# A change to a kernel

A Trainium2 kernel in Tile. Each change is traced through the code before it is run; then its result is given, and at the end why.

## The inputs

From the reference program:

~~~python
kernel_name = 'mk_conv_preact_d2_conv_nhwc128_18a271'
~~~

The reference program's inputs, by name, type and shape:

~~~text
x: float32 [4, 48, 48, 128]
L0_conv_in_proj_w: float32 [512, 128]
L0_conv_conv_w: float32 [256, 1, 3, 3]
L0_conv_conv_b: float32 [256]
L0_conv_x_proj_w: float32 [4, 40, 256]
L0_conv_dt_proj_w: float32 [4, 256, 8]
L0_conv_dt_proj_b: float32 [4, 256]
L0_conv_A_logs: float32 [1024, 16]
L0_conv_Ds: float32 [1024]
L0_conv_norm_g: float32 [256]
L0_conv_norm_b: float32 [256]
L0_conv_out_proj_w: float32 [128, 256]
L1_conv_wK: float32 [2, 1, 32, 16, 16, 2]
L1_conv_wKs: float32 [32, 1]
L1_conv_bKs: float32 [32]
L1_conv_wQ: float32 [2, 1, 32, 16, 16, 2]
L1_conv_wQs: float32 [32, 1]
L1_conv_bQs: float32 [32]
L1_conv_wV: float32 [2, 1, 32, 16, 16, 2]
L1_conv_wVs: float32 [32, 1]
L1_conv_bVs: float32 [32]
L1_conv_wP: float32 [2, 32, 1, 32, 32, 2]
L1_conv_wPs: float32 [1, 32]
L1_conv_bPs: float32 [1]
L1_conv_wM0: float32 [2, 1, 1, 32, 32, 2]
L1_conv_wM0s: float32 [1, 1]
L1_conv_bM0s: float32 [1]
L1_conv_wM1: float32 [2, 1, 1, 32, 32, 2]
L1_conv_wM1s: float32 [1, 1]
L1_conv_bM1s: float32 [1]
L1_conv_norm_g: float32 [6]
L1_conv_norm_b: float32 [6]
~~~

## The kernel

This version passes the check below. Parts that the changes do not touch are left out, as marked.

~~~python
import math
from collections import deque
from contextlib import ExitStack
from functools import partial
import concourse.bass as bass
import concourse.tile as tile
from concourse import mybir
from concourse._compat import with_exitstack
F32 = mybir.dt.float32
BF16 = mybir.dt.bfloat16
AF = mybir.ActivationFunctionType
ALU = mybir.AluOpType
AX = mybir.AxisListType
PSUM = bass.MemoryType.PSUM
DRAM = bass.MemoryType.DRAM
B, T, H, W = 4, 48, 48, 128
BT = B * T
# ... lines 18 to 23 left out
NX = 112
BANK = 512
NH = 32
LC = 480
# ... lines 28 to 32 left out
class _OrderedEngine:
    def __init__(self, tc, engine):
        self._tc, self._engine = tc, engine
    def __getattr__(self, op):
# ... lines 37 to 52 stand in the diff
    ps_y = ctx.enter_context(tc.tile_pool(name="l0_psy", bufs=1, space=PSUM))
    dram = ctx.enter_context(tc.tile_pool(name="l0_dram", bufs=8, space=DRAM))
    def load_x(b, name):
        x = one.tile([128, 1, L], F32, tag="x", name=f"{name}{b}")
# ... lines 57 to 60 left out
    ident = const.tile([128, 128], F32, name="ident")
    nc.sync.dma_start(ident, io["c_ident"])
    gmat = const.tile([128, 128], F32, name="gmat")
# ... lines 64 to 106 left out
    eps = const.tile([128, 1], F32, name="eps")
# ... lines 108 to 113 left out
    def side(name):
# ... lines 115 to 134 left out
        st = small.tile([128, 6, 6], F32, tag="st", name=f"st{b}")
# ... lines 136 to 139 left out
        mv = small.tile([128, 2], F32, tag="mv", name=f"mv{b}")
        on.vector.bn_aggr(mv, st)
        aff = small.tile([128, 2], F32, tag="aff", name=f"aff{b}")
# ... lines 143 to 145 left out
        pw = side(f"pw{b}")
# ... lines 147 to 155 left out
    def project_in(b, f, x, made, pad, s, n):
        r0, nr = s // H, n // H
# ... lines 158 to 162 left out
        on.scalar.activation(
# ... lines 164 to 166 left out
            bias=made["wb"][:, f : f + 1],
        )
    def convolve(b, f, cdiag, pad, xc, s, n):
        ends = (1, 3, 5, 7, 8) if b < 2 else (1, 2, 3, 4, 5, 6, 8)
        r0, nr = s // H, n // H
# ... lines 172 to 209 left out
    def front(b, made):
# ... lines 211 to 214 left out
        for f in range(NF):
# ... lines 216 to 219 left out
            yield FREE
            for s, n in CHUNKS:
                yield from project_in(b, f, x, made, pad, s, n)
                yield FREE
            for s, n in CHUNKS:
                yield from convolve(b, f, cdiag, pad, xc, s, n)
                yield FREE
        for f in range(NF):
            on.scalar.activation(xc[:, f], xc[:, f], AF.Silu)
# ... lines 229 to 235 stand in the diff
        for i, n in enumerate(("c_FH", "c_FHI", "c_IH")):
            nc.sync.dma_start(m[i], io[n])
        for n in range(2):
            for c in range(2):
                for i in range(2):
                    nc.sync.dma_start(w[i * 48 : (i + 1) * 48, n, c], io[f"wM{n}"][c])
        on.gpsimd.tensor_scalar(not_0, ident[0:96, 0:1], -1.0, 1.0, ALU.mult, ALU.add)
        on.gpsimd.tensor_sub(not_0, not_0, ident[0:96, 48:49])
        yield FREE
# ... lines 245 to 279 left out
    def project_chunk(c, w_dt, xc):
        k, s, n = c.k, c.s, c.n
        src = at(xc, k, s, n)
# ... lines 283 to 294 left out
        for q in range(2):
            on.tensor.matmul(px[0:NX, 0:n], less[:, q], c.bs[:, 0:n], start=False, stop=True, skip_group_check=True)
            yield
            rows = slice(64 + 32 * q, NX)
# ... lines 299 to 331 left out
        ws = one.tile([128, (T + 2) * (H + 2)], F32, tag="pad", name=f"ws{t}")
        z = ws[:, 0 : NF * LC].rearrange("p (f n) -> p f n", f=NF)
        rs, xo = ws[:, NF * LC : (NF + 1) * LC], ws[:, (NF + 1) * LC : (NF + 2) * LC]
        pm = side(f"pm{t}")
# ... lines 336 to 341 left out
        pv = side(f"pv{t}")
# ... lines 343 to 364 left out
        pr = side(f"pr{t}")
# ... lines 366 to 374 left out
    das = [ps_a.tile([128, 2 * BANK], F32, name=f"da{j}") for j in range(2)]
    for da in das:
# ... lines 377 to 403 left out
    def spread(u):
        c, i, n = u.c, u.i, u.c.n
        if i == N - 1:
            done[0] = c.number + 1
        if i % 4 == POOLS:
            return
        u.pb = ps_b.tile([128, 512], F32, tag="pb", name=f"pb{c.t}_{i}")
        on.tensor.matmul(
            u.pb[:, 0:n], pick[:, i : i + 1].to_broadcast([NX, 128]), c.bs[:, 0:n], start=True, stop=True
        )
# ... lines 414 to 421 left out
        u.da = das[i % 2]
# ... lines 423 to 477 left out
    WAIT, FREE = object(), object()
    current = [None]
    done = [0]
    later, backs = deque(), deque()
    def piece():
        for gen in [current[0]] if current[0] else list(later):
# ... lines 484 to 489 left out
    def drain(gen):
        while gen in later:
# ... lines 492 to 516 left out
        gen = project(c.b, c.k, directions[j], c.im["xc"])
# ... lines 518 to 522 left out
    first = directions[0]
# ... lines 524 to 560 left out
    for _ in range(len(window)):
# ... lines 562 to 566 left out
def group_affine(nc, pool, psum, gmat, eps, mean, var, scale, shift, n, name):
    pm = psum.tile([128, 512], F32, tag="pp", name=f"gm_{name}")
    mc = pool.tile([128, n], F32, tag="gmc", name=f"gmc_{name}")
    nc.vector.tensor_copy(mc, mean)
    nc.tensor.matmul(pm[:, 0:n], gmat, mc, start=True, stop=True)
    gm = pool.tile([128, n], F32, tag="gm", name=f"gmean_{name}")
    nc.vector.tensor_copy(gm, pm[:, 0:n])
    d = pool.tile([128, n], F32, tag="gd", name=f"gd_{name}")
    nc.vector.tensor_sub(d, mc, gm)
    nc.vector.tensor_mul(d, d, d)
    nc.vector.tensor_add(d, d, var)
    pv = psum.tile([128, 512], F32, tag="pp", name=f"gv_{name}")
    nc.tensor.matmul(pv[:, 0:n], gmat, d, start=True, stop=True)
    sd = pool.tile([128, n], F32, tag="gs", name=f"gs_{name}")
    nc.scalar.activation(sd, pv[:, 0:n], AF.Sqrt, bias=eps)
    nc.vector.reciprocal(scale, sd)
    nc.vector.tensor_mul(shift, gm, scale)
    nc.vector.tensor_scalar_mul(shift, shift, -1.0)
@with_exitstack
def layer1(ctx, tc, io, x1_dram, out):
# ... lines 587 to 593 stand in the diff
    on = Ordered(tc)
    img = ctx.enter_context(tc.tile_pool(name="l1_img", bufs=1))
    dmas = [nc.sync, nc.scalar]
    def load(name, shape, src, eng=nc.sync):
        t = const.tile(shape, F32, name=name)
        eng.dma_start(t, src)
        return t
    def everywhere(name, src, n):
        return load(name, [128, n], src.partition_broadcast(128), nc.scalar)
    xa = img.tile([128, H, BT], F32, name="xa")
    ident = load("ident1", [128, 128], io["c_ident"])
    fh = load("fh", [96, 96], io["c_FH"])
    x_in = [imgs.tile([128, 2, H, T], F32, tag=f"p{p}", name=f"x_in{p}") for p in range(2)]
    for b in range(B):
        for s, n in CHUNKS if b == B - 1 else [(0, L)]:
            h = slice(s // T, (s + n) // T)
            nc.sync.dma_start(x_in[b // 2][:, b % 2, h], x1_dram[b][:, h])
    gmat = load("gmat1", [128, 128], io["c_group"])
    fw = load("fw", [128, 66], io["c_FW"])
    eps = const.tile([128, 1], F32, name="eps1")
    nc.gpsimd.memset(eps, 1e-5)
    mean_m = const.tile([128, 32], F32, name="mean_m")
    nc.gpsimd.memset(mean_m, 1.0 / (H * W))
    over_h = const.tile([H, H], F32, name="over_h")
# ... lines 618 to 627 stand in the diff
    turn = [0]
    def evacuate(dst, src):
        turn[0] += 1
        if turn[0] % 2:
# ... lines 632 to 768 stand in the diff
    zp = ctx.enter_context(tc.tile_pool(name="l1_z", bufs=1))
    mid = ctx.enter_context(ExitStack())
    pm = mid.enter_context(tc.tile_pool(name="l1_mid", bufs=1))
    attn_c = pm.tile([128, B, 4, 3, 64], F32, name="attn_c")
    dxt = dram.tile([B, 4, T, 3 * NC], F32, name="dxt")
    early = ctx.enter_context(ExitStack())
    pe = early.enter_context(tc.tile_pool(name="l1_early", bufs=1))
    qs = pe.tile([128, 4, 3, B, 64], F32, name="qs")
    nc.gpsimd.memset(qs, 0.0)
    ks = pe.tile([128, 4, 3, B, T], F32, name="ks")
# ... lines 779 to 785 left out
    def prepare():
        for t in (sel_q, sel_q0, sel_k, sel_k0, sel_a, sel_b, one_q, one_k):
            nc.gpsimd.memset(t, 0.0)
        nc.gpsimd.memset(ones_t, 1.0)
        nc.gpsimd.memset(one_q[:, 8:9], 1.0)
        nc.gpsimd.memset(one_k[:, 7:9], 1.0)
        def pick(dst, n, part, moves):
            for o, y, m in moves:
                nc.gpsimd.tensor_copy(dst[:, n, o : o + m], fh[:, part * 48 + y : part * 48 + y + m])
        low, high, rb, ra = (0, 0, 8), (8, 36, 12), 32, 8
        gen_q = [low, high, (20, rb, 4), (24, rb, 4), (28, ra, 4)]
        gen_k = [low, high, (20, rb, 4), (24, ra, 4), (28, rb, 4)]
        zero_q = [(0, 1, 7), (12, rb, 4), (16, rb, 4), (20, ra, 4), (24, ra, 4)]
        zero_k = [(0, 1, 7), (12, rb, 4), (16, ra, 4), (20, rb, 4), (24, ra, 4)]
        for part in range(2):
            pick(sel_q, 1 + part, part, gen_q)
            pick(sel_k, 2 - part, part, gen_k)
            pick(sel_q0, 1 + part, part, zero_q)
            pick(sel_k0, 2 - part, part, zero_k)
            pick(sel_a, part, part, [(0, 0, 12), (12, 36, 12)])
            pick(sel_b, part, part, [(24, ra, 4)])
        pick(sel_q0, 1, 0, [(7, 0, 1), (9, 36, 1)])
        pick(sel_q0, 1, 1, [(10, 36, 1)])
        pick(sel_k0, 2, 0, [(7, 0, 1), (8, 0, 1), (9, 36, 1), (10, 36, 1)])
        pick(sel_k0, 1, 1, [(9, 36, 1), (10, 36, 1)])
        for t in (sel_q, sel_q0, sel_k, sel_k0):
            nc.gpsimd.tensor_add(t[:, 0], t[:, 1], t[:, 2])
    def products():
# ... lines 814 to 818 left out
        with ExitStack() as pw:
            q1 = pw.enter_context(tc.tile_pool(name="l1_v1", bufs=1))
            ps_t = pw.enter_context(tc.tile_pool(name="l1_vt", bufs=2, space=PSUM))
            n_row = q1.tile([1, 2, 2, 128], F32, name="n_row")
            n_col = q1.tile([128, 2, 2], F32, name="n_col")
# ... lines 824 to 828 left out
            pn = ps_t.tile([128, 512], F32, tag="tr", name="pn")
            for side in range(2):
                for z in range(2):
                    for k in range(4):
                        zero = z and k == 0
                        for o, e in counts[side][int(zero)]:
                            nc.gpsimd.memset(n_row[:, side, z, 32 * k + o : 32 * k + e], 2.0 if zero else 1.0)
# ... lines 836 to 877 stand in the diff
            on.vector.tensor_scalar(g_qk[:, 2], gi, -1.0, None, ALU.mult)
            g0 = g_qk[0:32, :, 0]
            on.vector.tensor_scalar(g0, g0, 0.25, None, ALU.mult)
            sp = q1.tile([1, 2, 4, NH], F32, name="sp")
            for side, n in enumerate(("Q", "K")):
                nc.sync.dma_start(sp[:, side, 0], io["w" + n][0][0:1])
                nc.sync.dma_start(sp[:, side, 1], io["b" + n + "s"][None, :])
                for c in range(2):
                    nc.sync.dma_start(sp[:, side, 2 + c], io["w" + n][c][12:13])
# ... lines 887 to 898 left out
                on.vector.tensor_sub(u[:, i, 1], u[:, i, 1], u[:, i, 0])
                nc.sync.dma_start(g_qk[7 + i : 8 + i, :, 0], u[:, i])
    pair_t = []
    with ExitStack() as ph:
# ... lines 903 to 947 stand in the diff
                pt = psum.tile([128, 512], F32, tag="mm", name=f"pxn{p}_{q}")
                for i in range(4):
                    nc.tensor.transpose(
                        pt[0:96, i * 128 : (i + 1) * 128], xa[:, q + i, p * 96 : p * 96 + 96], ident
# ... lines 952 to 958 left out
        for j in range(4):
            for dst, sel, sel0, one in ((qs, sel_q, sel_q0, one_q), (ks, sel_k, sel_k0, one_k)):
                for n in range(3):
                    p = psum.tile([128, 512], F32, tag="mm", name=f"psel{j}_{n}")
                    for k in range(4):
                        first = j == 0 and k == 0
# ... lines 965 to 971 left out
                    pv = p[:, 0:BT].rearrange("p (b t) -> p b t", t=T)
                    nc.scalar.copy(dst[:, j, n, :, 0:T], pv)
        for j in range(4):
            for c in range(2):
                p = psum.tile([128, 512], F32, tag="mm", name=f"pplain{j}_{c}")
                for k in range(4):
                    kx = 4 * j + k
                    o = p[32 * k : 32 * k + 32, 0:BT]
                    nc.tensor.matmul(o, sel_a[:, c], a2[:, 16 + kx], start=True, stop=(kx == 0))
                    if kx:
# ... lines 982 to 988 stand in the diff
        for b in range(B):
            bs = slice(b * T, (b + 1) * T)
            p = psum.tile([128, 512], F32, tag="mm", name=f"ps0_{b}")
# ... lines 992 to 996 left out
            nc.scalar.copy(s0[:, b], p[0:T, 0:T])
    with ExitStack() as ph:
        p2 = ph.enter_context(tc.tile_pool(name="l1_p2", bufs=2))
        pf = ph.enter_context(tc.tile_pool(name="l1_pf", bufs=5))
# ... lines 1001 to 1028 left out
        for pair in range(2):
            sc = ps_1.tile([128, 4, 512], F32, tag="sc", name=f"sc{pair}")
            for jn in range(12):
# ... lines 1032 to 1035 left out
                for b in range(2):
                    f.append(pf.tile(shape, F32, tag="f", name=f"f{pair}_{jn}_{b}"))
# ... lines 1038 to 1062 left out
            for g in range(4):
                t = f"{pair}_{g}"
                v = sc[:, g, 0 : 8 * T].rearrange("p (h s) -> p h s", s=T)
                shape = [128, 8, T]
                mx = p2.tile([128, 8], F32, tag="mx", name=f"mx{t}")
                nc.vector.tensor_reduce(mx, v, AX.X, ALU.max)
                s = p2.tile(shape, F32, tag="s", name=f"s{t}")
                nc.vector.tensor_sub(s, v, mx[:, :, None].to_broadcast(shape))
                nc.scalar.activation(s, s, AF.Exp, scale=scale)
                sm = p2.tile([128, 8], F32, tag="sm", name=f"sm{t}")
                nc.vector.tensor_reduce(sm, s, AX.X, ALU.add)
                nc.vector.reciprocal(sm, sm)
                sn = p2.tile([128, 3, 8, 16], F32, tag="sn", name=f"sn{t}")
                nc.vector.tensor_mul(
                    sn.rearrange("t q h r -> t h q r"),
                    s.rearrange("t h (q r) -> t h q r", r=16),
                    sm[:, :, None, None].to_broadcast([128, 8, 3, 16]),
                )
                p = pst.tile([128, 512], F32, tag="tr", name=f"pat{t}")
                for q in range(3):
                    nc.tensor.transpose(
                        p[:, q * 128 : (q + 1) * 128], sn[:, q].rearrange("t h r -> t (h r)"), ident
                    )
                nc.scalar.copy(
                    attn_c[:, 2 * pair : 2 * pair + 2, g],
                    p[:, 0:384].rearrange("p (q b t) -> p b q t", b=2, t=64),
                )
        for _ in beside:
            pass
# ... lines 1092 to 1094 left out
    with ExitStack() as ph:
        p1 = ph.enter_context(tc.tile_pool(name="l1_q1", bufs=1))
        p2 = ph.enter_context(tc.tile_pool(name="l1_q2", bufs=2))
        pg = ph.enter_context(tc.tile_pool(name="l1_qg", bufs=4))
        ps_t = ph.enter_context(tc.tile_pool(name="l1_qt", bufs=1, space=PSUM))
        ps_g = ph.enter_context(tc.tile_pool(name="l1_qp", bufs=2, space=PSUM))
# ... lines 1101 to 1112 stand in the diff
            e = p1.tile([128, 3, 3 * T], F32, tag=f"e_w{g}", name=f"e_w{g}")
            nc.gpsimd.memset(e, 0.0)
            nc.vector.tensor_scalar(e[:, :, T : 2 * T], mask, wpv[:, 0, g : g + 1], None, ALU.mult)
            e_w.append(e)
        for pair in range(2):
            p = ps_t.tile([128, 512], F32, tag="tr", name=f"pa0{pair}")
# ... lines 1119 to 1130 left out
            nc.scalar.copy(a0_bd[:, pair], p[0:96, 0:96])
        for pair in range(2):
            for k in range(4):
                acc = [ps_y.tile([128, 512], F32, tag=f"acc{c}", name=f"acc{pair}_{k}_{c}") for c in range(3)]
                gr = []
# ... lines 1136 to 1155 stand in the diff
                        nc.scalar.copy(gp[:, :, 0:NC], r[:, 0:2])
                        v = p2.tile([128, 2, 2, NC], F32, tag="v", name=f"v{t}")
                        nc.vector.tensor_mul(
                            v, gp[:, None, :, 0:NC].to_broadcast([128, 2, 2, NC]), x[:, :, 0:2]
                        )
                        v3 = p2.tile([128, 2, NC], F32, tag="v3", name=f"v3{t}")
                        nc.gpsimd.tensor_mul(v3, r[:, 2:3].to_broadcast([128, 2, NC]), x[:, :, 2])
                        first, last = (q == 0 and g == 0), (q == 2 and g == 3)
# ... lines 1164 to 1175 left out
                a1, a2, a3 = (v[:, 0:NC].rearrange("p (k y) -> p k y", y=48) for v in (s1, acc[1], acc[2]))
# ... lines 1177 to 1180 left out
                    p = ps_t.tile([128, 512], F32, tag="tr", name=f"pz{pair}_{k}_{k4}")
# ... lines 1182 to 1191 left out
    psum = ctx.enter_context(tc.tile_pool(name="l1_ps", bufs=6, space=PSUM))
    psst = ctx.enter_context(tc.tile_pool(name="l1_pss2", bufs=1, space=PSUM))
    work = ctx.enter_context(tc.tile_pool(name="l1_work", bufs=3))
    vec = ctx.enter_context(tc.tile_pool(name="l1_vec", bufs=1))
# ... lines 1196 to 1203 left out
    P = 96
    QB = 4
# ... lines 1206 to 1222 left out
    one1 = vec.tile([1, 1], F32, name="one1")
# ... lines 1224 to 1227 left out
    ga, gb, c0, cm, b15, gw0, w11, w2 = (cst[:, i : i + 1] for i in range(8))
# ... lines 1229 to 1241 left out
    class Strand:
# ... lines 1243 to 1248 left out
            return psum.tile([128, 512], F32, tag="mm", name=f"{name}_{self.p}")
# ... lines 1250 to 1255 left out
        def sums(self, parts):
            for g, lhs, src, first, last in parts:
                on.tensor.matmul(
                    self.st[32 * g : 32 * g + 32, 0 : QB * P], lhs, src, start=first, stop=last, skip_group_check=True
                )
# ... lines 1261 to 1269 left out
        def rsqrt(self, name, v, bias, scale=1.0):
# ... lines 1271 to 1286 left out
        def load_a2(self, name):
            nonlocal a2_all
            if a2_all is None:
                a2_all = zp.tile([96, 2, 33, P], F32, tag="z96", name="a2_m")
            self.a2 = a2_all[:, self.p, 0:32]
            da = self.da.rearrange("(c k) h t -> c h k t", c=2)
            for k0 in range(0, 32, 8):
                for c in range(2):
                    nc.sync.dma_start(self.a2[48 * c : 48 * c + 48, k0 : k0 + 8], da[c, :, k0 : k0 + 8])
                yield
        def along_h(self, name, fill, more=None, beside=None):
            self.de = dram.tile([2, H, 32, P], F32, name=f"de_{name}_{self.p}")
            self.wait = []
            for k in range(0, 32, 4):
# ... lines 1301 to 1304 left out
                if len(self.wait) > 1:
                    self.sums(self.wait.pop(0))
# ... lines 1307 to 1398 left out
        def p2(self):
# ... lines 1400 to 1404 left out
            def more(e, k0):
                n = k0 // 8
                t = self.product(e, None, k0, "sqe0")
                self.wait.append([(2 * (n % 2) + i, one_s[0:96], t[i], n < 2, n >= 2) for i in range(2)])
# ... lines 1409 to 1462 left out
        def p4(self):
# ... lines 1464 to 1467 left out
            def more(e, k0):
                ts = [self.product(e, None, k0, "sqe1"), self.product(e, self.a2[:, k0 : k0 + 8], k0, "ce1")]
                self.wait.append(
# ... lines 1471 to 1559 left out
        for n, _ in enumerate(main()):
# ... lines 1561 to 1563 left out
        for _ in tail:
            pass
        tail = end()
    for _ in tail:
# ... lines 1568 to 1573 left out
    fw = np.stack([np.cos(a), -np.sin(a)], 1) / (H * W)
# ... lines 1575 to 1580 left out
    weight = np.where(np.arange(32) == 0, 1.0, 2.0)[:, None]
    iw = np.stack([weight * np.cos(b), -weight * np.sin(b)], 0)
    rows = list(range(12)) + list(range(36, 48))
# ... lines 1584 to 1593 left out
    d24, d48 = projection(24, 0.5), projection(48, 1.0)
# ... lines 1595 to 1612 left out
    p0 = {k[len("L0_conv_") :]: np.asarray(v) for k, v in inputs.items() if k.startswith("L0_conv_")}
# ... lines 1614 to 1644 left out
def kernel(**inputs):
# ... lines 1646 to 1648 left out
    arrays, io = {}, {}
    for name, a in _laid_out(inputs).items():
        arrays[f"in_{name}"] = a
        io[name] = nc.dram_tensor(f"in_{name}", a.shape, mybir.dt.from_np(a.dtype), kind="ExternalInput").ap()
    out = nc.dram_tensor("out_0", (B, T, H, W), F32, kind="ExternalOutput").ap()
    with tile.TileContext(nc) as tc:
        with tc.tile_pool(name="between", bufs=1, space=DRAM) as between:
# ... lines 1656 to 1660 left out
~~~

## The check

Each version is built for the chip and then run in the instruction-level simulator with its race detector on. The run must end, and the outputs must be finite and agree with the reference within bounds. A version can fail by a data race, a semaphore race, a deadlock, NaN or inf, wrong values, a read of memory that it has not written, or a refusal by the build. The simulator fills memory that was never written with NaN and refuses most reads of bytes that still belong to an earlier tile. Tile gives a tile its slot at its first write; tiles of one tag take their slots in the order in which the code first writes them, while other ready work may be reordered; a deadlock over slots is found when the kernel is built. The race detector takes semaphore waits and drains, with what follows from them, as order. Queue order serves between TensorE's matmuls and transposes, except in the row-tile case below; on another engine it does not order a compute instruction's write after an earlier compute instruction's read, whatever the distance. It also counts as data races, when nothing orders them, two engines on one PSUM bank and 32-partition quadrant, reads included; two matmuls from different row tiles of one tiling mode into one bank and quadrant; and two Pool instructions in which different Q7 cores both read or both write the same 16 partitions, the cores being counted from each operand's start partition. A wait on an engine's compute instruction covers its earlier compute instructions. Most reads of SBUF or PSUM bytes last written under another tensor's name are refused, padding included.

## Change 1, to the kernel above

~~~diff
--- before.py
+++ after.py
@@ -37,16 +37,16 @@
         emit = getattr(self._engine, op)
         return lambda *args, **kw: self._tc.keep_in_program_order(emit(*args, **kw))
 @with_exitstack
-def first_layer(ctx, tc, io, x1_dram, sp_dram):
+def first_layer(ctx, tc, io, x1_dram, sp_dram, d_w, d_m):
     nc = tc.nc
     on = Ordered(tc)
     const = ctx.enter_context(tc.tile_pool(name="l0_const", bufs=1))
+    small = ctx.enter_context(tc.tile_pool(name="l0_small", bufs=2))
     one = ctx.enter_context(tc.tile_pool(name="l0_one", bufs=1))
     two = ctx.enter_context(tc.tile_pool(name="l0_two", bufs=2))
     three = ctx.enter_context(tc.tile_pool(name="l0_three", bufs=3))
     four = ctx.enter_context(tc.tile_pool(name="l0_four", bufs=4))
     ring = ctx.enter_context(tc.tile_pool(name="l0_ring", bufs=7))
-    small = ctx.enter_context(tc.tile_pool(name="l0_small", bufs=2))
     ps_a = ctx.enter_context(tc.tile_pool(name="l0_psa", bufs=1, space=PSUM))
     ps_s = ctx.enter_context(tc.tile_pool(name="l0_pss", bufs=1, space=PSUM))
     ps_b = ctx.enter_context(tc.tile_pool(name="l0_psb", bufs=1, space=PSUM))
@@ -229,7 +229,32 @@
         yield
     def matrices():
         room = one.tile([128, 9, 128], F32, tag="cdiag", name="matrices")
-        room = room.rearrange("p a b -> p (a b)")[0:96]
+        room = room.rearrange("p a b -> p (a b)")
+        zero = room[:, 1120:1152]
+        on.gpsimd.memset(zero, 0.0)
+        for of in range(2):
+            nc.sync.dma_start(
+                d_w[of].rearrange("p c j h -> p (c j) h"), zero[:, None].to_broadcast([128, 8, NH])
+            )
+            nc.sync.dma_start(d_m[of], zero[0:32, None].to_broadcast([32, 2, NH]))
+        yield FREE
+        general = [(0, 0, 8), (8, 12, 12), (20, 8, 4)]
+        for of, name in enumerate(("wQ", "wK")):
+            at_8 = 24 + 4 * of
+            for c in range(2):
+                src = io[name][c].rearrange("(j k r) h -> j k r h", k=4, r=24)
+                dst = d_w[of].rearrange("(k o) c j h -> c j k o h", k=4)[c]
+                for o, r, m in general + [(at_8, 8, 4)]:
+                    for j in range(4):
+                        k = int(j == 0)
+                        nc.sync.dma_start(dst[j][k:, o : o + m], src[j][k:, r : r + m])
+                    yield FREE
+                for o, r, m in ((0, 1, 7), (12, 8, 4), (16 + 4 * of, 8, 4)):
+                    nc.sync.dma_start(d_w[of][o : o + m, c, 0], io[name][c][r : r + m])
+                for o, r, m in ((0, 23, 7), (20 - 4 * of, 16, 4), (24, 16, 4)):
+                    nc.sync.dma_start(d_m[of][o : o + m, c], io[name][c][r - m + 1 : r + 1][::-1])
+                yield FREE
+        room = room[0:96]
         m = [room[:, i * 96 : (i + 1) * 96] for i in range(10)]
         w = room[:, 960:1088].rearrange("p (n c k) -> p n c k", n=2, c=2)
         not_0 = room[:, 1088:1089]
@@ -587,7 +612,9 @@
     nc = tc.nc
     dram = ctx.enter_context(tc.tile_pool(name="l1_dram", bufs=1, space=DRAM))
     sp_d = [dram.tile([96, 32, 96], F32, name=f"sp_d{i}") for i in range(2)]
-    io["first"](sp_d)
+    d_w = [dram.tile([128, 2, 4, NH], F32, name=f"d_w{i}") for i in range(2)]
+    d_m = [dram.tile([32, 2, NH], F32, name=f"d_m{i}") for i in range(2)]
+    io["first"](sp_d, d_w, d_m)
     imgs = ctx.enter_context(tc.tile_pool(name="l1_imgs", bufs=1, side="right"))
     const = ctx.enter_context(tc.tile_pool(name="l1_const", bufs=1, side="right"))
     small = ctx.enter_context(tc.tile_pool(name="l1_small", bufs=2, side="right"))
@@ -618,10 +645,10 @@
     nc.gpsimd.memset(over_h, 1.0 / H)
     over_w = const.tile([128, T], F32, name="over_w")
     nc.gpsimd.memset(over_w, 1.0 / W)
-    g_of = const.tile([128, B, 128], F32, name="g_of")
+    g_of = const.tile([128, 2, 128], F32, name="g_of")
     nc.gpsimd.memset(g_of, 0.0)
-    for b in range(B):
-        nc.gpsimd.memset(g_of[32 * b : 32 * b + 32, b], 1.0 / 32)
+    for b in range(2):
+        nc.gpsimd.memset(g_of[64 * b : 64 * b + 64, b], 1.0 / 32)
     n_g = everywhere("n_g", io["L1_norm_g"], 6)
     n_b = everywhere("n_b", io["L1_norm_b"], 6)
     HB = 8
@@ -632,137 +659,103 @@
             nc.scalar.copy(dst, src)
         else:
             nc.vector.tensor_copy(dst, src)
-    def first_norm(psum, work, x, aff, y):
-        pm = psum.tile([128, 512], F32, tag="st", name="pm_in")
-        a_m = small.tile([128, B], F32, tag="a_m", name="a_m")
-        nc.vector.tensor_scalar(a_m, aff[:, 0], 1.0 / (H * W), None, ALU.mult)
-        def sums(p, what, weight):
-            for q in range(0, H, HB):
-                for b in range(B):
-                    nc.tensor.matmul(
-                        p[32 * b : 32 * b + 32, 0 : HB * T],
-                        weight(b),
-                        what(b, q),
-                        start=(q == 0),
-                        stop=(q == H - HB),
-                    )
-        def spread(p, name, more=False):
-            v = small.tile([128, T], F32, tag="in_s", name=f"in_{name}")
-            nc.vector.tensor_reduce(v, p[:, 0 : HB * T].rearrange("p (h t) -> p t h", t=T), AX.X, ALU.add)
-            o = psum.tile([128, 512], F32, tag="st", name=f"po_{name}")
-            for b in range(B):
+    def statistics(psum, p, x):
+        mv = small.tile([128, 2, 2], F32, tag=f"mv{p}", name=f"mv{p}", bufs=1)
+        for b in range(2):
+            st = small.tile([128, 6, 6], F32, tag="st", name=f"st1_{p}_{b}")
+            for q in range(6):
+                nc.vector.bn_stats(st[:, q], x[:, b, q * HB : (q + 1) * HB].rearrange("p h t -> p (h t)"))
+            nc.vector.bn_aggr(mv[:, b], st)
+        aff = small.tile([128, 2, 2], F32, tag=f"aff{p}", name=f"aff{p}", bufs=1)
+        group_affine(on, small, psum, gmat, eps, mv[:, :, 0], mv[:, :, 1], aff[:, 0], aff[:, 1], 2, f"l1{p}")
+        return aff
+    def forward_w(psum, work, p, x, aff):
+        da = dram.tile([2, 33, H, 96], F32, name=f"da_x{p}")
+        fwa = work.tile([128, 2, 66], F32, tag="fwa", name=f"fwa{p}")
+        for b in range(2):
+            on.vector.tensor_scalar(fwa[:, b], fw, aff[:, 0, b : b + 1], None, ALU.mult)
+        pb = psum.tile([128, 512], F32, tag="mm", name=f"pfwb{p}")
+        on.tensor.matmul(pb[0:66, 0:2], fw, aff[:, 1], start=True, stop=True)
+        fwb = small.tile([66, 2], F32, tag="fwb", name=f"fwb{p}")
+        on.scalar.copy(fwb, pb[0:66, 0:2])
+        for q in range(0, H, HB):
+            a = work.tile([66, HB, 2, T], F32, tag="a", name=f"a_{p}_{q}")
+            for b in range(2):
+                pa = psum.tile([128, 512], F32, tag="mm", name=f"pa_{p}_{q}_{b}")
+                on.tensor.matmul(pa[0:66, 0 : HB * T], fwa[:, b], x[:, b, q : q + HB], start=True, stop=True)
+                v = pa[0:66, 0 : HB * T].rearrange("p (h t) -> p h t", t=T)
+                if b:
+                    on.scalar.activation(a[:, :, b], v, AF.Identity, bias=fwb[:, b : b + 1])
+                else:
+                    on.vector.tensor_scalar(a[:, :, b], v, fwb[:, b : b + 1], None, ALU.add)
+            nc.scalar.dma_start(
+                da.rearrange("c k h t -> (c k) h t")[:, q : q + HB], a.rearrange("p h b t -> p h (b t)")
+            )
+            yield
+        yield da
+    def first_norm(psum, work, p, x, aff, y):
+        a_m = small.tile([128, 2], F32, tag="a_m", name=f"a_m{p}")
+        on.vector.tensor_scalar(a_m, aff[:, 0], 1.0 / (H * W), None, ALU.mult)
+        quarters = [(2 * b + i, b, 24 * i) for b in range(2) for i in range(2)]
+        def spread(t, name, more=False):
+            v = small.tile([128, T], F32, tag="in_s", name=f"in_{name}{p}")
+            on.vector.tensor_reduce(v, t[:, 0 : HB * T].rearrange("p (h t) -> p t h", t=T), AX.X, ALU.add)
+            o = psum.tile([128, 512], F32, tag="st", name=f"po_{name}{p}", bufs=2)
+            for b in range(2):
                 ob = o[:, b * T : (b + 1) * T]
-                nc.tensor.matmul(ob, g_of[:, b], v, start=True, stop=not more)
+                on.tensor.matmul(ob, g_of[:, b], v, start=True, stop=not more)
                 if more:
-                    nc.tensor.matmul(
+                    on.tensor.matmul(
                         ob, aff[:, 1, b : b + 1].to_broadcast([128, 128]), over_w, start=False, stop=True
                     )
             return o
-        sums(pm, lambda b, q: x[b // 2][:, b % 2, q : q + HB], lambda b: a_m[:, b : b + 1].to_broadcast([128, 32]))
+        pm = psum.tile([128, 512], F32, tag="st", name=f"pm{p}", bufs=2)
+        for q in range(0, 24, HB):
+            for i, b, h in quarters:
+                on.tensor.matmul(
+                    pm[32 * i : 32 * i + 32, 0 : HB * T],
+                    a_m[:, b : b + 1].to_broadcast([128, 32]),
+                    x[:, b, h + q : h + q + HB],
+                    start=(q == 0),
+                    stop=(q == 16),
+                )
+        yield
         om = spread(pm, "m", True)
-        m = small.tile([128, B, T], F32, tag="in_m", name="in_m")
-        for b in range(B):
-            nc.vector.tensor_scalar(
+        m = small.tile([128, 2, T], F32, tag="in_m", name=f"in_m{p}")
+        for b in range(2):
+            on.vector.tensor_scalar(
                 m[:, b], om[:, b * T : (b + 1) * T], -1.0, aff[:, 1, b : b + 1], ALU.mult, ALU.add
             )
         yield
-        pv = psum.tile([128, 512], F32, tag="st", name="pv_in")
-        for q in range(0, H, HB):
-            sq = work.tile([128, B, HB, T], F32, tag="blk", name=f"sq_{q}")
-            for b in range(B):
-                d = y[:, q : q + HB, b * T : (b + 1) * T]
-                nc.vector.scalar_tensor_tensor(
-                    d,
-                    x[b // 2][:, b % 2, q : q + HB],
-                    aff[:, 0, b : b + 1],
-                    m[:, b, None, :].to_broadcast([128, HB, T]),
-                    ALU.mult,
-                    ALU.add,
+        pv = psum.tile([128, 512], F32, tag="st", name=f"pv{p}", bufs=2)
+        for i, b, h in quarters:
+            d = y[:, h : h + 24, p * 96 + b * T : p * 96 + (b + 1) * T]
+            on.vector.scalar_tensor_tensor(
+                d,
+                x[:, b, h : h + 24],
+                aff[:, 0, b : b + 1],
+                m[:, b, None, :].to_broadcast([128, 24, T]),
+                ALU.mult,
+                ALU.add,
+            )
+            sq = work.tile([128, 24, T], F32, tag="sq", name=f"sq{p}_{i}")
+            on.scalar.activation(sq, d, AF.Square)
+            yield
+            for q in range(0, 24, HB):
+                on.tensor.matmul(
+                    pv[32 * i : 32 * i + 32, 0 : HB * T], mean_m, sq[:, q : q + HB], start=(q == 0), stop=(q == 16)
                 )
-                nc.scalar.activation(sq[:, b], d, AF.Square)
-                nc.tensor.matmul(
-                    pv[32 * b : 32 * b + 32, 0 : HB * T],
-                    mean_m,
-                    sq[:, b],
-                    start=(q == 0),
-                    stop=(q == H - HB),
-                )
-            yield
+        yield
         ov = spread(pv, "v")
-        r = small.tile([128, BT], F32, tag="in_r", name="in_r")
-        nc.scalar.activation(r, ov[:, 0:BT], AF.Sqrt, bias=eps)
-        nc.vector.reciprocal(r, r)
-        nc.vector.tensor_scalar(r, r, n_g[:, 0:1], None, ALU.mult)
+        r = small.tile([128, 96], F32, tag=f"in_r{p}", name=f"in_r{p}", bufs=1)
+        on.scalar.activation(r, ov[:, 0:96], AF.Sqrt, bias=eps)
+        on.vector.reciprocal(r, r)
+        on.vector.tensor_scalar(r, r, n_g[:, 0:1], None, ALU.mult)
         yield r
-    def forward_w(psum, work, x, aff, name):
-        da = dram.tile([2, 33, H, BT], F32, name=f"da_{name}")
-        fwa = work.tile([128, B, 66], F32, tag="fwa", name="fwa", bufs=1)
-        for b in range(B):
-            nc.vector.tensor_scalar(fwa[:, b], fw, aff[:, 0, b : b + 1], None, ALU.mult)
-        pb = psum.tile([128, 512], F32, tag="mm", name="pfwb")
-        nc.tensor.matmul(pb[0:66, 0:B], fw, aff[:, 1], start=True, stop=True)
-        fwb = small.tile([66, B], F32, tag="fwb", name="fwb")
-        nc.scalar.copy(fwb, pb[0:66, 0:B])
-        for q in range(0, H, HB):
-            a = work.tile([66, HB, BT], F32, tag="blk", name=f"a_{name}{q}")
-            for b in range(B):
-                p = psum.tile([128, 512], F32, tag="mm", name=f"pa_{name}{q}_{b}")
-                nc.tensor.matmul(
-                    p[0:66, 0 : HB * T], fwa[:, b], x[b // 2][:, b % 2, q : q + HB], start=True, stop=True
-                )
-                o, v = a[:, :, b * T : (b + 1) * T], p[0:66, 0 : HB * T].rearrange("p (h t) -> p h t", t=T)
-                if b % 2:
-                    nc.scalar.activation(o, v, AF.Identity, bias=fwb[:, b : b + 1])
-                else:
-                    nc.vector.tensor_scalar(o, v, fwb[:, b : b + 1], None, ALU.add)
-            nc.scalar.dma_start(da.rearrange("c k h t -> (c k) h t")[:, q : q + HB], a)
-            yield
-        yield da
-    def load_a2(a2, da, n):
-        for c in range(2):
-            for i, s in enumerate(range(0, n, 11)):
-                e = min(s + 11, n)
-                dmas[i % 2].dma_start(a2[c * 48 : (c + 1) * 48, s:e], da[c, s:e].rearrange("k h t -> h k t"))
     ws_v = everywhere("ws_v", io["wVs"].rearrange("h o -> (h o)"), NH)
     ws_p = everywhere("ws_p", io["wPs"].rearrange("o h -> (o h)"), NH)
     NC = 384
     dgt = dram.tile([4, NH, 3 * NC], F32, name="dgt")
-    with ExitStack() as pw:
-        ps_t = pw.enter_context(tc.tile_pool(name="l1_wt", bufs=2, space=PSUM))
-        q1 = pw.enter_context(tc.tile_pool(name="l1_w1", bufs=1))
-        w_p = q1.tile([128, 12, 2, NH], F32, name="w_p")
-        w_v = q1.tile([128, 6, 2, NH], F32, name="w_v")
-        d48 = [q1.tile([128, 128], F32, name=f"d48{c}") for c in range(2)]
-        for c in range(2):
-            dmas[c].dma_start(w_p[:, :, c], io["wP"][c].rearrange("(j p) h -> p j h", p=128))
-            dmas[c].dma_start(w_v[:, :, c], io["wV"][c].rearrange("(j p) h -> p j h", p=128))
-            dmas[c].dma_start(d48[c], io[("c_D48r", "c_D48i")[c]])
-        for c in range(2):
-            p = ps_t.tile([128, 512], F32, tag="tr", name=f"pv48{c}")
-            nc.tensor.matmul(p[:, 0:NH], d48[c], w_v[:, 0, c], start=True, stop=True)
-            nc.scalar.copy(w_v[:, 0, c], p[:, 0:NH])
-        gw = q1.tile([128, 12, 3, NH], F32, name="gw")
-        for c in range(2):
-            nc.vector.tensor_mul(gw[:, :, c], w_p[:, :, c], ws_v[:, None, :].to_broadcast([128, 12, NH]))
-        half = [128, 6, NH]
-        for c in range(2):
-            g6 = gw[:, 0:6, c]
-            t1 = q1.tile(half, F32, tag="gt", name=f"gt{c}_0")
-            nc.vector.tensor_mul(t1, w_v[:, :, c], ws_p[:, None, :].to_broadcast(half))
-            nc.vector.tensor_add(g6, g6, t1)
-            for i in range(2):
-                t2 = q1.tile(half, F32, tag="gt", name=f"gt{c}_{i + 1}")
-                nc.vector.tensor_mul(t2, w_p[:, 0:6, i], w_v[:, :, (c + i) % 2])
-                (nc.vector.tensor_sub if c == 0 and i == 1 else nc.vector.tensor_add)(g6, g6, t2)
-        nc.vector.tensor_add(gw[:, :, 2], gw[:, :, 0], gw[:, :, 1])
-        for k in range(4):
-            gt = q1.tile([NH, 3, NC], F32, name=f"gtt{k}")
-            for c in range(3):
-                p = ps_t.tile([128, 512], F32, tag="tr", name=f"pgt{k}_{c}")
-                for j in range(3):
-                    nc.tensor.transpose(p[0:NH, j * 128 : (j + 1) * 128], gw[:, 3 * k + j, c], ident)
-                nc.scalar.copy(gt[:, c], p[0:NH, 0:NC])
-            nc.sync.dma_start(dgt[k], gt.rearrange("h c n -> h (c n)"))
     ws_q = everywhere("ws_q", io["wQs"].rearrange("h o -> (h o)"), NH)
     ws_k = everywhere("ws_k", io["wKs"].rearrange("h o -> (h o)"), NH)
     a0_bd = const.tile([96, 2, 96], F32, name="a0_bd")
@@ -836,42 +829,32 @@
                     i = 2 * side + z
                     nc.tensor.matmul(pn[:, i : i + 1], n_row[:, side, z], ones_t[:, 0:1], start=True, stop=True)
             nc.scalar.copy(n_col, pn[:, 0:4].rearrange("p (s z) -> p s z", z=2))
-            def weights(side, name, ws, gen, zero, mirror):
-                w = q1.tile([128, 4, 2, NH], F32, name=f"w_{name}")
-                w2 = q1.tile([32, 2, NH], F32, name=f"w2_{name}")
-                nc.gpsimd.memset(w, 0.0)
-                nc.gpsimd.memset(w2, 0.0)
-                for c in range(2):
-                    src = io[name][c].rearrange("(j k r) h -> k r j h", k=4, r=24)
-                    for k in range(4):
-                        j0 = int(k == 0)
-                        for o, r, m in gen:
-                            nc.sync.dma_start(w[32 * k + o : 32 * k + o + m, j0:4, c], src[k, r : r + m, j0:4])
-                    row = io[name][c]
-                    for o, r, m in zero:
-                        nc.sync.dma_start(w[o : o + m, 0, c], row[r : r + m])
-                    for o, r, m in mirror:
-                        for i in range(m):
-                            nc.sync.dma_start(w2[o + i : o + i + 1, c], row[r - i : r - i + 1])
-                for j in range(4):
+            def weights(side, ws):
+                w = q1.tile([128, 2, 4, NH], F32, name=f"w_{side}")
+                w2 = q1.tile([32, 2, NH], F32, name=f"w2_{side}")
+                nc.sync.dma_start(w, d_w[side])
+                nc.sync.dma_start(w2, d_m[side])
+                for z, j in ((1, slice(0, 1)), (0, slice(1, 4))):
+                    v = w[:, 0, j]
                     on.vector.scalar_tensor_tensor(
-                        w[:, j, 0], ws, n_col[:, side, int(j == 0) : int(j == 0) + 1], w[:, j, 0], ALU.mult, ALU.add
+                        v,
+                        ws[:, None].to_broadcast([128, j.stop - j.start, NH]),
+                        n_col[:, side, z : z + 1],
+                        v,
+                        ALU.mult,
+                        ALU.add,
                     )
                 on.vector.tensor_add(w[0:32, 0, 0], w[0:32, 0, 0], w2[:, 0])
-                on.vector.tensor_sub(w[0:32, 0, 1], w[0:32, 0, 1], w2[:, 1])
+                on.vector.tensor_sub(w[0:32, 1, 0], w[0:32, 1, 0], w2[:, 1])
                 return w
-            b_gen = [(0, 0, 8), (8, 12, 12), (20, 8, 4)]
-            w_q = weights(0, "wQ", ws_q, b_gen + [(24, 8, 4)], [(0, 1, 7), (12, 8, 4), (16, 8, 4)],
-                          [(0, 23, 7), (20, 16, 4), (24, 16, 4)])
-            w_k = weights(1, "wK", ws_k, b_gen + [(28, 8, 4)], [(0, 1, 7), (12, 8, 4), (20, 8, 4)],
-                          [(0, 23, 7), (16, 16, 4), (24, 16, 4)])
+            w_q, w_k = weights(0, ws_q), weights(1, ws_k)
             shape = [128, 4, NH]
             gr, gi, t1, t2 = (q1.tile(shape, F32, name=f"g_{i}") for i in range(4))
-            on.vector.tensor_mul(gr, w_q[:, :, 0], w_k[:, :, 0])
-            on.vector.tensor_mul(t1, w_q[:, :, 1], w_k[:, :, 1])
+            on.vector.tensor_mul(gr, w_q[:, 0], w_k[:, 0])
+            on.vector.tensor_mul(t1, w_q[:, 1], w_k[:, 1])
             on.vector.tensor_add(g_qk[:, 0], gr, t1)
-            on.vector.tensor_mul(gi, w_q[:, :, 1], w_k[:, :, 0])
-            on.vector.tensor_mul(t2, w_q[:, :, 0], w_k[:, :, 1])
+            on.vector.tensor_mul(gi, w_q[:, 1], w_k[:, 0])
+            on.vector.tensor_mul(t2, w_q[:, 0], w_k[:, 1])
             on.vector.tensor_sub(gi, gi, t2)
             on.vector.tensor_sub(g_qk[:, 1], gi, g_qk[:, 0])
             on.vector.tensor_add(gi, gi, g_qk[:, 0])
@@ -903,45 +886,82 @@
         psum = ph.enter_context(tc.tile_pool(name="l1_ps0", bufs=3, space=PSUM))
         psst = ph.enter_context(tc.tile_pool(name="l1_ps0s", bufs=1, space=PSUM))
         work = ph.enter_context(tc.tile_pool(name="l1_work0", bufs=2))
-        mv = small.tile([128, B, 2], F32, tag="mv", name="mv1")
-        for b in range(B):
-            st = small.tile([128, 6, 6], F32, tag="st", name=f"st1_{b}")
-            for q in range(6):
-                v = x_in[b // 2][:, b % 2, q * HB : (q + 1) * HB]
-                nc.vector.bn_stats(st[:, q], v.rearrange("p h t -> p (h t)"))
-            nc.vector.bn_aggr(mv[:, b], st)
-        aff = small.tile([128, 2, B], F32, tag="aff", name="aff1")
-        group_affine(nc, small, psst, gmat, eps, mv[:, :, 0], mv[:, :, 1], aff[:, 0], aff[:, 1], B, "l1")
-        norm = first_norm(psst, work, x_in, aff, xa)
-        trans = forward_w(psum, work, x_in, aff, "x")
-        next(norm)
-        for _ in range(6):
+        prepare()
+        rs, das = [], []
+        for p in range(2):
+            aff = statistics(psst, p, x_in[p])
+            norm = first_norm(psst, work, p, x_in[p], aff, xa)
+            trans = forward_w(psum, work, p, x_in[p], aff)
+            next(norm)
             next(trans)
             next(norm)
-        da = next(trans)
-        r0 = next(norm)
-        prepare()
+            for _ in range(5):
+                next(trans)
+                next(norm)
+            das.append(next(trans))
+            rs.append(next(norm))
+        with ExitStack() as pw:
+            ps_t = pw.enter_context(tc.tile_pool(name="l1_wt", bufs=2, space=PSUM))
+            q1 = pw.enter_context(tc.tile_pool(name="l1_w1", bufs=1, side="right"))
+            w_p = q1.tile([128, 12, 2, NH], F32, name="w_p")
+            w_v = q1.tile([128, 6, 2, NH], F32, name="w_v")
+            d48 = [q1.tile([128, 128], F32, name=f"d48{c}") for c in range(2)]
+            for c in range(2):
+                dmas[c].dma_start(w_p[:, :, c], io["wP"][c].rearrange("(j p) h -> p j h", p=128))
+                dmas[c].dma_start(w_v[:, :, c], io["wV"][c].rearrange("(j p) h -> p j h", p=128))
+                dmas[c].dma_start(d48[c], io[("c_D48r", "c_D48i")[c]])
+            for c in range(2):
+                p = ps_t.tile([128, 512], F32, tag="tr", name=f"pv48{c}")
+                nc.tensor.matmul(p[:, 0:NH], d48[c], w_v[:, 0, c], start=True, stop=True)
+                nc.scalar.copy(w_v[:, 0, c], p[:, 0:NH])
+            gw = q1.tile([128, 12, 3, NH], F32, name="gw")
+            for c in range(2):
+                nc.vector.tensor_mul(gw[:, :, c], w_p[:, :, c], ws_v[:, None, :].to_broadcast([128, 12, NH]))
+            half = [128, 6, NH]
+            for c in range(2):
+                g6 = gw[:, 0:6, c]
+                t1 = q1.tile(half, F32, tag="gt", name=f"gt{c}_0")
+                nc.vector.tensor_mul(t1, w_v[:, :, c], ws_p[:, None, :].to_broadcast(half))
+                nc.vector.tensor_add(g6, g6, t1)
+                for i in range(2):
+                    t2 = q1.tile(half, F32, tag="gt", name=f"gt{c}_{i + 1}")
+                    nc.vector.tensor_mul(t2, w_p[:, 0:6, i], w_v[:, :, (c + i) % 2])
+                    (nc.vector.tensor_sub if c == 0 and i == 1 else nc.vector.tensor_add)(g6, g6, t2)
+            nc.vector.tensor_add(gw[:, :, 2], gw[:, :, 0], gw[:, :, 1])
+            for k in range(4):
+                gt = q1.tile([NH, 3, NC], F32, name=f"gtt{k}")
+                for c in range(3):
+                    p = ps_t.tile([128, 512], F32, tag="tr", name=f"pgt{k}_{c}")
+                    for j in range(3):
+                        nc.tensor.transpose(p[0:NH, j * 128 : (j + 1) * 128], gw[:, 3 * k + j, c], ident)
+                    nc.scalar.copy(gt[:, c], p[0:NH, 0:NC])
+                nc.sync.dma_start(dgt[k], gt.rearrange("h c n -> h (c n)"))
         pl = ph.enter_context(tc.tile_pool(name="l1_plain", bufs=1))
         plain = pl.tile([128, 4, 2, BT], F32, name="plain")
         a2 = zp.tile([96, 33, BT], F32, tag="z96", name="a2_x")
-        load_a2(a2, da, 33)
-        p0 = psst.tile([128, 512], F32, tag="st", name="p0_x")
-        nc.tensor.matmul(p0[0:H, 0:BT], over_h, a2[0:H, 0], start=True, stop=True)
-        nc.vector.tensor_sub(a2[0:H, 0], a2[0:H, 0], p0[0:H, 0:BT])
-        for s in range(0, 33, 11):
-            v = a2[:, s : s + 11]
-            nc.vector.tensor_mul(v, v, r0[0:96, None, :].to_broadcast([96, 11, BT]))
         b48 = small.tile([128, 1], F32, tag="b48", name="b48")
         nc.vector.tensor_scalar(b48, n_b[:, 0:1], 1.0 / H, None, ALU.mult)
-        nc.vector.tensor_scalar(a2[0:H, 0], a2[0:H, 0], b48[0:H], None, ALU.add)
-        products()
         one1 = small.tile([1, 1], F32, tag="one1", name="one1_x")
         nc.gpsimd.memset(one1, 1.0)
-        pr = psst.tile([128, 512], F32, tag="st", name="pr0")
+        pr = psst.tile([128, 512], F32, tag="pp", name="pr0")
         r_t = small.tile([96, 2], F32, tag="r_t", name="r_t")
         for p in range(2):
-            nc.tensor.matmul(pr[0:96, p : p + 1], r0[0:1, p * 96 : p * 96 + 96], one1, start=True, stop=True)
-        nc.scalar.copy(r_t, pr[0:96, 0:2])
+            a2p = a2[:, :, p * 96 : (p + 1) * 96]
+            for s, e in ((0, 17), (17, 33)):
+                for c in range(2):
+                    dmas[c].dma_start(
+                        a2p[c * 48 : (c + 1) * 48, s:e], das[p][c, s:e].rearrange("k h t -> h k t")
+                    )
+            on.tensor.matmul(pr[0:96, p : p + 1], rs[p][0:1], one1, start=True, stop=True)
+            on.scalar.copy(r_t[:, p : p + 1], pr[0:96, p : p + 1])
+            p0 = psst.tile([128, 512], F32, tag="st", name=f"p0_x{p}", bufs=2)
+            on.tensor.matmul(p0[0:H, 0:96], over_h, a2p[0:H, 0], start=True, stop=True)
+            on.vector.tensor_sub(a2p[0:H, 0], a2p[0:H, 0], p0[0:H, 0:96])
+            for s, e in ((0, 17), (17, 33)):
+                v = a2p[:, s:e]
+                on.vector.tensor_mul(v, v, rs[p][0:96, None, :].to_broadcast([96, e - s, 96]))
+            on.vector.tensor_scalar(a2p[0:H, 0], a2p[0:H, 0], b48[0:H], None, ALU.add)
+        products()
         for p in range(2):
             pair_t.append(imgs.tile([128, H, 128], F32, tag=f"p{p}", name=f"xnt{p}"))
             for q in range(0, H, 4):
@@ -982,7 +1002,7 @@
                         nc.tensor.matmul(o, sel_b[:, c], a2[:, kx], start=False, stop=True)
                 evacuate(plain[:, j, c], p[:, 0:BT])
         f32 = load("f32", [96, 24], io["c_F32"])
-        pu = psst.tile([128, 512], F32, tag="st", name="pu")
+        pu = psst.tile([128, 512], F32, tag="st", name="pu", bufs=2)
         nc.tensor.matmul(pu[0:24, 0:BT], f32, a2[:, 32], start=True, stop=True)
         u32 = const.tile([24, BT], F32, name="u32")
         nc.scalar.copy(u32, pu[0:24, 0:BT])
@@ -1101,12 +1121,14 @@
         ps_y = ph.enter_context(tc.tile_pool(name="l1_qy", bufs=1, space=PSUM))
         wpv = p1.tile([128, 2, 4], F32, name="wpv")
         mask = p1.tile([128, 3, T], F32, name="mask")
-        for i in range(8):
-            rows = slice(i * 16, i * 16 + 16)
-            for c, n in enumerate(("wPs", "wVs")):
-                w = io[n].rearrange("a b -> (a b)").rearrange("(g i) -> i g", i=8)
-                dmas[c].dma_start(wpv[rows, c], w[i].partition_broadcast(16))
-            nc.sync.dma_start(mask[rows], io["c_ident"][0:T, 0:T].rearrange("(q r) s -> r q s", r=16))
+        for c, n in enumerate(("wPs", "wVs")):
+            w = io[n].rearrange("a b -> (a b)")
+            for g in range(4):
+                dmas[c].dma_start(wpv[:, c, g : g + 1], w[8 * g : 8 * g + 8][:, None].to_broadcast([8, 16]))
+        for q in range(3):
+            dmas[q % 2].dma_start(
+                mask[:, q], io["c_ident"][16 * q : 16 * q + 16, 0:T][None].to_broadcast([8, 16, T])
+            )
         nc.vector.tensor_mul(wpv[:, 0], wpv[:, 0], wpv[:, 1])
         e_w = []
         for g in range(4):
@@ -1136,20 +1158,18 @@
                 for q in range(3):
                     x = p2.tile([128, 2, 3, NC], F32, tag="xrep", name=f"xrep{pair}_{k}_{q}")
                     for b in range(2):
-                        for i in range(8):
-                            nc.sync.dma_start(
-                                x[16 * i : 16 * i + 16, b].rearrange("p c n -> p (c n)"),
-                                dxt[2 * pair + b, k, q * 16 : q * 16 + 16],
-                            )
+                        nc.sync.dma_start(
+                            x[:, b].rearrange("p c n -> p (c n)"),
+                            dxt[2 * pair + b, k, q * 16 : q * 16 + 16][None].to_broadcast([8, 16, 3 * NC]),
+                        )
                     for g in range(4):
                         t = f"{pair}_{k}_{q}_{g}"
                         if q == 0:
                             r = pg.tile([128, 3, NC], F32, tag="grep", name=f"grep{t}")
-                            for i in range(8):
-                                nc.sync.dma_start(
-                                    r[16 * i : 16 * i + 16].rearrange("p c n -> p (c n)"),
-                                    dgt[k, 8 * g + i].partition_broadcast(16),
-                                )
+                            nc.sync.dma_start(
+                                r.rearrange("p c n -> p (c n)"),
+                                dgt[k, 8 * g : 8 * g + 8][:, None].to_broadcast([8, 16, 3 * NC]),
+                            )
                             gr.append(r)
                         r = gr[g]
                         gp = ps_g.tile([128, 2, 512], F32, tag="gp", name=f"gp{t}")
~~~

### Trace

1. Hunks in order.
- `first_layer` takes `d_w`, `d_m`; pool `l0_small` opens earlier.
- `matrices()` zeroes columns 1120:1152 of the `cdiag` tile and builds `d_w`, `d_m` in DRAM by DMA.
- `layer1` makes four DRAM tiles and passes them on.
- `g_of` becomes `[128, 2, 128]`.
- `statistics`, `forward_w`, `first_norm` work per pair; tags `a`, `sq`, `fwa`, `st` (bufs=2), `in_r{p}`, `mv{p}`, `aff{p}`. The `gw`/`dgt` block leaves its place.
- `weights` reads `d_w`, `d_m`, with layout c before j.
- The phase runs `prepare()` first, loops over pairs, holds the `gw` block in a right-side pool, and loads `a2` per pair.
- `pu` gets `bufs=2`.
- `wpv`, `mask`, `xrep`, `grep` fills become broadcast-source DMAs.

2. `room` has 9*128 = 1152 columns. `m` uses 0:960, `w` 960:1088, `not_0` column 1088; `zero` is 1120:1152. Disjoint. The memset covers 128 partitions before the DMAs read them. The fill shapes are `[128, 8, 32]` on both sides, and `[32, 2, 32]` for `d_m`. Every byte of the DRAM tiles is written under its own name.

3. Does the new gather match the old one? Old: for k=0, j runs 1..3; for k=1..3, j runs 0..3. New: j=0 takes `[1:, ...]`, j=1..3 take `[0:, ...]`. Same set. With j=0, o=8, r=12, m=12 both sides are `[3, 12, 32]`; with j=3 they are `[4, 12, 32]`. `at_8` is 24 for Q and 28 for K, as before. Zero rows: third offset 16 for Q, 20 for K. Mirror offsets: 20, 24 for Q and 16, 24 for K. All equal the old lists.

4. Mirror rows: r=23, m=7 slices 17:24, reversed, so row o+i gets 23-i. For r=16, m=4 it is 13:17 reversed, giving 16-i. Correct, if the AP accepts `[::-1]`. A negative step in a DRAM source is an address pattern; no printed line settles the builder's acceptance. This stays a residual build risk.

5. Who calls `first_layer` with the new arguments? `io["first"](sp_d, d_w, d_m)`; the binding is among the lines left out. `partial` is imported, and a partial would pass the extra positions through. The extra `yield FREE` points lie in a generator whose driver is partly left out; no printed line shows a fixed count of trips.

6. `weights`: `w[:, 0, j]` with slice 0:1 takes n_col index 1, slice 1:4 takes index 0, as `int(j == 0)` did. Shapes are `[128, 1, 32]` and `[128, 3, 32]`, the broadcast likewise. The imaginary subtraction becomes `w[0:32, 1, 0]`, which is c=1, j=0. The products use `[:, 0]` and `[:, 1]` of shape `[128, 4, 32]`. Consistent.

7. Is the mean still right? `quarters` gives (0,0,0), (1,0,24), (2,1,0), (3,1,24). Trips q=0, 8, 16: start at 0, stop at 16; rows h+q cover 0..23 and 24..47. Each quadrant has 32 equal rows holding half an image's sum. `g_of[0:64, 0]` = 1/32 adds 64 rows: 32*(A+B)/32 = A+B. Right; for b=1 rows 64:128 do the same. The variance path has the same form with `mean_m`. The four accumulation groups sit in different 32-partition quadrants, so by the Trainium skill's PSUM page one start does not clear another's bits. In `spread`, group b=0 ends before b=1 starts in the same bank, so nothing still accumulates there.

8. Generator counts. `first_norm` yields: 1 after pm, 2 after m, 3-6 in the quarters, 7 after the loop, 8 is `r`. Driver: norm 1; trans 1 and norm 2; five trips take trans 2-6 and norm 3-7; then trans 7 is `da`, norm 8 is `r`. Neither returns early nor hands back None.

9. Could slots deadlock? `st` has two: pm, po_m, pv, po_v. pv's first write needs pm released, which the vector reduce before po_m does. po_v needs po_m released; its last readers, the two m operations, precede. pm of pair 1 needs pv free; the reduce in `spread(pv)` is earlier. `sq` has two slots: the matmuls of quarter i are emitted before quarter i+1's Square. `a` is freed by its DMA, which waits on the evacuations. `rs` lives past the loop, but `in_r0` and `in_r1` are separate tags. `aff{p}` and `mv{p}` likewise. No cycle. `group_affine` gets `on`, using only its vector, tensor and scalar engines; its `pp` pv follows the copy out of pm.

10. PSUM banks: `mm` 3, `st` 2, `pp` 1, plus `l1_wt` 2, total 8 of 8. `l1_wt` closes before `products()` opens `l1_vt` with 2: again 8. `pr` uses `pp` with one slot, and `pu` and `p0_x` state `bufs=2`, matching the tag.

11. SBUF during the `gw` block, bytes per partition: xa 36864; image slots 2*24576 = 49152; z96 25344; attn_c 12288; qs 12288; ks 9216; work0 2*(3072 + 4608 + 528) = 16416; gw block 3072+1536+1024+4608+768+18432 = 29440. Sum 191008. Usable is about 208 KiB by the Trainium skill's SBUF page, leaving about 21,800 for the remaining tiles, `const`, `small` and the selector tiles among them. Printed const tiles are mostly 100 to 1000 bytes each, and `g_qk` about 1.5 KiB. The full total cannot be formed because declarations are left out; the visible scale fits, with some risk.

12. `a2` per pair: destination `[48, 17, 96]` against `das[p][c, s:e]` turned to `[48, 17, 96]`; slices 0:17 and 17:33 cover 33. Subtract p0, scale by `rs[p]`, add b48: the old order. Both column halves are filled before `products()` and the transposes. `rs[p][0:1]` is `[1, 96]` against `[1, 1]`, output `pr[0:96, p:p+1]`: legal. The copy of column 0 and the matmul to column 1 share a bank; Tile serializes such a same-bank pair of two engines within one tile.

13. `forward_w`: `a[:, :, b]` is `[66, 8, 48]`, the same as `v`. Stored rows are `[66, 8, 96]`, matching `da`. All of `da` is written over q=0..40.

14. Broadcast DMAs. xrep: partition 16i+r takes row r of `[8, 16, 1152]`, as the eight old DMAs did. grep: partition 16i+r takes row 8g+i. wpv: 16i+r takes w[8g+i]. mask: `c_ident[16q+r]`. Values right. For `xrep`, `grep` and `mask` the shapes differ in rank (`[128, n]` against `[8, 16, n]`) with equal counts. The DMA page warns against an SBUF side that steps partitions in a later dim; here the written SBUF side keeps dim 0 of 128 and only the DRAM side is split. A repeated source is allowed by that page. Whether the builder splits the SBUF side is not shown.

15. Pool writes: `g_of[64:128, 1]` is written after the full memset, by differently counted cores. It is a write after a write on overlapping bytes of one tile, which Tile's dependency tracking orders. `prepare()` moved earlier reads only `fh`, whose load precedes it.

16. Weighing: no wrong value, cycle or unordered access was found. The remaining risks are build refusals: the reversed slice, unequal-rank DMAs, and the unseen part of the SBUF total. The riskiest new access is the read `nc.sync.dma_start(w, d_w[side])`, closed by the full zero fill `d_w[of].rearrange("p c j h -> p (c j) h")` followed by the tracked overwrites. The forecast is a pass.

Verdict before the run: it passes the check (chance of passing: 77 in 100).

### Result

The version was refused by the build.

~~~text
ValueError: I-18644: neuron-cc cannot compile the DMA traced at kernel.py:255. Its source access pattern on in_wQ is [[-32, 7], [1, 32]] ([step, count] in elements, after Bass reshaped it to match the other side), starting at element 736. Dim 0 has a step of -32, and only a later dim may step backwards through DRAM. Issue one DMA for each step of dim 0, or copy in forward order and reorder afterwards (a matmul with a flipped identity reverses the partitions of finite values).
  line 1679, in kernel: r = run_bass_kernel_spmd(nc, [arrays], core_ids=[0])
~~~

## Trying a fix

Step 4 of the trace left this open: the builder's acceptance of `[::-1]`. The message settles it for the source access on `in_wQ`. With `r` = 23 and `m` = 7 the slice is rows 17:24, reversed, of `NH` = 32 elements each. It starts at 23 * 32 = 736 and steps -32 seven times, and that row step is dim 0, which may not run backwards through DRAM. The offsets (16, 4) make the same pattern with count 4, for both values of `c` and for `wK`. The line set off by the change is the mirror `dma_start` into `d_m`. A repair has to supply row 23-i or 16-i to row `o + i` by forward accesses. One DMA for each row does so, as the replaced `weights` loop did. No other printed line reverses a DMA source.

~~~diff
--- before.py
+++ after.py
@@ -253,5 +253,6 @@
                     nc.sync.dma_start(d_w[of][o : o + m, c, 0], io[name][c][r : r + m])
                 for o, r, m in ((0, 23, 7), (20 - 4 * of, 16, 4), (24, 16, 4)):
-                    nc.sync.dma_start(d_m[of][o : o + m, c], io[name][c][r - m + 1 : r + 1][::-1])
+                    for i in range(m):
+                        nc.sync.dma_start(d_m[of][o + i : o + i + 1, c], io[name][c][r - i : r - i + 1])
                 yield FREE
         room = room[0:96]
~~~

Each mirror DMA now has one row of 32 forward elements on both sides, so no negative step remains. The 15 rows for each `c` and `of` make 60 small DMAs in all, with disjoint targets written after the zero fill. The message comes from the run call at line 1679, after the kernel was traced, so slots and shapes likely passed already. A second refusal or a simulator fault may still be hidden behind the first, but a pass is more likely. Chance of passing: 82 in 100.

The patched version passed the check.

The run confirms that the patched version builds and passes the check; it was not run on a chip. The patch cures the fault: row `o + i` still takes row `r - i`, and no order between engines is added. The try says that a repair has to use forward accesses; the message asks less, since it allows a backward step in a later dim. It gives up the merging of the mirror rows, so 12 DMAs become 60, while the build-up of `d_m` in DRAM stays. No other printed place needs the same mending.

## Why change 1 failed

The rule that decides the case comes from the message: only a later dim may step backwards through DRAM, and the outermost may not. Here `[::-1]` reverses the row dim, which is the outermost of the source. Before the change, `weights` copied the same rows one at a time from `row[r - i : r - i + 1]`. The descending order then lay in the Python loop and not in any access pattern.

On a chip. The build refuses this version, so no program exists and nothing reaches a chip.

The trace in hindsight. Step 4 reached the deciding line and worked out its rows correctly, but left it as "a residual build risk". It did not write out the source pattern or note that the reversed dim was the outermost one. The removed code was a signal: it issued `for i in range(m)` single-row DMAs for exactly these rows, and the new line was the only reversed one printed. Step 16 named the slice among the risks, still chose a pass, and gave the read `nc.sync.dma_start(w, d_w[side])` as the riskiest new access.

Step 15 says `prepare()` reads only `fh`. Its `pick` does, but the routine also reads the selector tiles it has just written, in `nc.gpsimd.tensor_add(t[:, 0], t[:, 1], t[:, 2])`. Step 11 added a partial sum, and its closing "fits, with some risk" was not established there; the build of the patched version settles that the space suffices.

To carry over. When a DMA reads a reversed slice of DRAM, write out its source pattern as [step, count], in the shape that matches the other side, and check that dim 0 does not step backwards. The build refuses that.
